# A change to a kernel

A Trainium2 kernel in raw Bass. Each change is traced through the code before it is run; then its result is given, and at the end why.

## The inputs

The reference program's inputs, by name, type and shape:

~~~text
x: float32 [6250, 96]
src: int32 [200000]
dst: int32 [200000]
edge_attr_32: float32 [200000, 32]
L0_gnn_W: float32 [96, 96]
L0_gnn_att_src: float32 [4, 24]
L0_gnn_att_dst: float32 [4, 24]
L0_gnn_gat_bias: float32 [96]
L0_gnn_proj_W: float32 [96, 96]
L0_gnn_proj_b: float32 [96]
L0_gnn_ln_g: float32 [96]
L0_gnn_ln_b: float32 [96]
L1_gnn_W1_msg: float32 [96, 96]
L1_gnn_W1_edge: float32 [32, 96]
L1_gnn_W1_root: float32 [96, 96]
L1_gnn_b1: float32 [96]
L1_gnn_W2_msg: float32 [96, 96]
L1_gnn_W2_edge: float32 [32, 96]
L1_gnn_W2_root: float32 [96, 96]
L1_gnn_b2: float32 [96]
L2_gnn_W1_l: float32 [96, 96]
L2_gnn_b1: float32 [96]
L2_gnn_W1_r: float32 [96, 96]
L2_gnn_W2_l: float32 [96, 96]
L2_gnn_b2: float32 [96]
L2_gnn_W2_r: float32 [96, 96]
L3_gnn_W1: float32 [96, 96]
L3_gnn_b1: float32 [96]
L3_gnn_W2: float32 [96, 96]
L3_gnn_b2: float32 [96]
L3_gnn_W3: float32 [96, 96]
L3_gnn_b3: float32 [96]
~~~

## The kernel

This version passes the check below. Parts that the changes do not touch are left out, as marked.

~~~python
from contextlib import ExitStack
import concourse.bass as bass
from concourse import mybir
P = 128
NODES = 6250
EDGES = 200000
DIM = 96
HEADS = 4
HDIM = DIM // HEADS
EDGE_DIM = 32
NB = -(-NODES // P)
NPAD = NB * P
# ... lines 13 to 15 left out
S = 8
T = -(-EDGES // (P * 2 * S)) * 2 * S
EPAD = P * T
ITERS = T // (2 * S)
SLOTS = 2 * ITERS
# ... lines 21 to 30 left out
GROUPS = NPAD // GN
BG = P // GN
TILES = EPAD // BF
# ... lines 34 to 39 stand in the diff
ROW_BYTES = 2 * CW
CH = 392
CHUNKS = STEPS // CH
TB_TILES = 7
assert HALF == CS * 2 * ITERS and CHUNKS * CH == STEPS and CW == CH
# ... lines 45 to 56 left out
PHASE_COLS = [W0 + HEADS, DIM] + [2 * DIM] * 4 + [DIM] * 3
# ... lines 58 to 62 left out
RING = 4
LAPS = SLOTS // RING
assert LAPS * RING == SLOTS
K9 = S + 1
AD_FIRST = 14 * S
COLUMNS_SLOT = 12
# ... lines 69 to 74 stand in the diff
        if f == phase and kind == "rows":
            return n
        n += NG
# ... lines 78 to 81 left out
def build(nc, x, src, dst, dst_before, src_tiles, dst_tiles, edge_attr, att_W, att_src, att_dst, gat_bias, proj_WT, proj_b, ln_g, ln_b,
# ... lines 83 to 85 left out
    def sb(name, shape, dt=F32):
        return ctx.enter_context(nc.sbuf_tensor(name, shape, dt))
    def sem(name):
        return ctx.enter_context(nc.semaphore(name))
# ... lines 90 to 93 left out
    counts16 = nc.dram_tensor("counts16", ((NB + 1) * P * BG, CW), BF16, kind="Internal").ap()
    counts = nc.dram_tensor("counts", ((NB + 1) * P * BG, CW), F32, kind="Internal").ap()
# ... lines 96 to 101 left out
    psX = ctx.enter_context(nc.psum_tensor("psX", [P, 1024], F32))
    psB = ctx.enter_context(nc.psum_tensor("psB", [P, 512], F32))
    weights = psB[:, 0:HEADS * K9].rearrange("p (h k) -> p h k", h=HEADS)
    X = sb("X", [P, NB, DIM])
    CG = sb("CG", [P, 4 * S * W0 + NB * DIM])
    C = CG[:, 4 * S * W0:].rearrange("p (b w) -> p b w", w=DIM)
    TB = sb("TB", [P, NB * W0])
    TB0 = TB[:, :].rearrange("p (b w) -> p b w", w=W0)
    TBW = TB[:, 0:NB * DIM].rearrange("p (b w) -> p b w", w=DIM)
    EG = sb("EG", [P, NB * W0])
# ... lines 112 to 120 left out
    BUF = sb("BUF", [P, 6 * T])
    SRC = BUF[:, 0:T].bitcast(I32)
    reset, same = BUF[:, T:2 * T], BUF[:, 2 * T:3 * T]
    BEYOND = BUF[:, 2 * T:6 * T].bitcast(BF16).rearrange("p (s n) -> p s n", s=2)
    STAGE = BUF[:, 3 * T:3 * T + 2 * 5 * CH].rearrange("p (s a k) -> p s a k", s=2, a=5)
    EA = BUF[:, 2 * T:2 * T + 4 * P].rearrange("p (s a m) -> p s a m", s=2, a=2)
    ring0 = 2 * T + 4 * P
    RHS = BUF[:, ring0:ring0 + CS * CW].bitcast(BF16).rearrange("p (j a c) -> p j a c", j=CS, a=2)
    LO = BUF[:, ring0 + CS * CW:ring0 + CS * (CW + P)].bitcast(BF16).rearrange("p (j a c) -> p j a c", j=CS, a=2)
    ring1 = ring0 + CS * (CW + P)
# ... lines 131 to 137 stand in the diff
    RHS32 = BUF[:, 0:2 * CW].rearrange("p (a c) -> p a c", a=2)
    LO32 = BUF[:, 2 * CW:2 * CW + 2 * P].rearrange("p (a c) -> p a c", a=2)
    ACC32 = BUF[:, 2 * CW + 2 * P:3 * CW + 2 * P]
    STEP = EG[:, 0:5 * HALF].rearrange("p (a k) -> p a k", a=5)
    ADDR = EG[0:1, 5 * HALF:6 * HALF].bitcast(I32)
    ROWS0 = CG[:, 0:RING * S * W0].rearrange("p (r k w) -> p r k w", r=RING, k=S)
    ROWSW = CG[:, 0:RING * S * DIM].rearrange("p (r k w) -> p r k w", r=RING, k=S)
    G = CG[:, 0:2 * S * W0].rearrange("p (s w) -> p s w", s=2)
    H = CG[:, 2 * S * W0:4 * S * W0].rearrange("p (s w) -> p s w", s=2)
    PARTS = CG[:, 0:NB * 3 * DIM // 2].bitcast(BF16).rearrange("p (b w) -> p b w", w=3 * DIM)
# ... lines 148 to 150 left out
    iota16 = sb("iota16", [P, CH], F16)
# ... lines 152 to 155 left out
    terms = sb("terms", [P, 2, HEADS, K9])
    maxima = sb("maxima", [P, 1 + HEADS * K9])
    max9 = maxima[:, 1:].rearrange("p (h k) -> p h k", k=K9)
    EX = sb("EX", [P, 2, 2, HEADS, K9])
    reset_heads = sb("reset_heads", [P, 2, HEADS, K9])
    WR = sb("WR", [DIM + 1, 9, 2 * DIM])
    WE = sb("WE", [P, 2, 4, DIM])
# ... lines 163 to 166 left out
    XTQ = sb("XTQ", [P, 2 * GB * P])
    XT = XTQ[0:DIM + 1, 0:2 * GB * P].rearrange("k (j m) -> k j m", j=2)
    STG = sb("STG", [P, 2 * GB * DIM])
    state_cols = [STG[:, 0:SW * K9].rearrange("p (c k) -> p c k", k=K9), XTQ[:, 0:SW * K9].rearrange("p (c k) -> p c k", k=K9)]
    state_flat = [STG[:, 0:SW * K9], XTQ[:, 0:SW * K9]]
    max_cols = [STG[:, 0:DIM * K9].rearrange("p (c k) -> p c k", k=K9), XTQ[:, 0:DIM * K9].rearrange("p (c k) -> p c k", k=K9)]
# ... lines 173 to 176 left out
    reset_cols = reset_flat.rearrange("p (c k) -> p c k", k=K9)
# ... lines 178 to 181 left out
    ones = sb("ones", [P, P])
# ... lines 183 to 228 left out
    RAW_T = BUF[:, 3 * T:3 * T + TB_TILES * BF].bitcast(I32)
# ... lines 230 to 233 left out
    TILE_PARTS = C[:, :, :].rearrange("p b d -> p (b d)")[:, 0:4 * TB_TILES * BF // 2].bitcast(BF16).rearrange(
# ... lines 235 to 240 left out
    BELOW = EG[:, 2 * GB * RUN:3 * GB * RUN].rearrange("p (j r) -> p j r", j=GB)
    KEY = EG[0:NB, 3600:3600 + 2 * P].bitcast(I32).rearrange("p (a m) -> p a m", a=2)
    SHIFT = SEL16[:, 0:4 * P].bitcast(F32).rearrange("p (a m) -> p a m", a=2)
# ... lines 244 to 253 stand in the diff
    consts_made = sem("consts_made")
    filled = sem("filled")
    weights_made = sem("weights_made")
# ... lines 257 to 280 left out
    ad_made = sem("ad_made")
    ad_stored = sem("ad_stored")
    ad_scattered = sem("ad_scattered")
# ... lines 284 to 290 stand in the diff
    ends8_loaded = sem("ends8_loaded")
    before_ready = sem("before_ready")
    before_used = sem("before_used")
# ... lines 294 to 303 left out
    onehot_ready = sem("onehot_ready")
    counted = sem("counted")
    acc_ready = sem("acc_ready")
    flushed = [sem(f"flushed{j}") for j in range(CS)]
# ... lines 308 to 324 left out
    eterm_used = sem("eterm_used")
    scanned = sem("scanned")
    pass_begun = sem("pass_begun")
    resets_ready = sem("resets_ready")
    scales_made = sem("scales_made")
    scales_ready = sem("scales_ready")
# ... lines 331 to 337 stand in the diff
    normed = sem("normed")
    sqrt_in = sem("sqrt_in")
    sqrt_done = sem("sqrt_done")
# ... lines 341 to 343 left out
    dve_step = sem("dve_step")
# ... lines 345 to 362 left out
    input_loads += [(WE[c * EDGE_DIM:(c + 1) * EDGE_DIM, m, c, :], w) for m, w in enumerate((m1_edge, m2_edge)) for c in range(4)]
# ... lines 364 to 371 left out
    def load_blocks(eng, name, n, exact16):
        half = slice(0, BLOCK // 2) if name == "sp" else slice(BLOCK // 2, BLOCK)
        def load(i, j):
            B = n * NB + j
# ... lines 376 to 389 left out
    def _(pool):
# ... lines 391 to 407 left out
        def gather_slot(u, tab, rows_in):
            for k in range(S):
                pool.indirect_dma_start(
                    out=rows_in[:, u % RING, k, :], out_offset=None, in_=tab,
                    in_offset=bass.IndirectOffsetOnAxis(ap=SRC[:, u * S + k:u * S + k + 1], axis=0)).then_inc(
# ... lines 413 to 444 left out
        for q in range(GATHER_PASSES):
# ... lines 446 to 450 left out
            for r in range(RING):
                pool.wait_ge(hist_stored[r], 16 * LAPS * (q + 1))
# ... lines 453 to 455 left out
            if q in MAX_PASSES:
                for j in range(CS):
                    pool.wait_ge(flushed[j], 16 + 16 * (MAX_PASSES.index(q) + 1) * 2 * ITERS)
# ... lines 459 to 466 left out
    def _(sp):
# ... lines 468 to 473 left out
        sp.dma_start(ad_starts.rearrange("(p a t) h -> p a (t h)", p=P, a=HEADS),
                     H[:, :, :].rearrange("p s w -> p (s w)")[:, 0:T].unsqueeze(1).broadcast_to([P, HEADS, T])
# ... lines 476 to 484 left out
        def edge_pass(q):
            if q in MAX_PASSES:
                m = MAX_PASSES.index(q)
                if m == 0:
                    for c in range(2):
                        sp.wait_ge(stage_stored[c], 32)
# ... lines 491 to 497 stand in the diff
                sp.dma_start(ADDR, step_rows[:, m * HALF:(m + 1) * HALF]).then_inc(steps_loaded, 16)
                if m == 0:
                    sp.wait_ge(acc_zeroed, 1)
                    for j in range(CS):
                        sp.dma_start(counts16[TRASH + j:TRASH + j + P * BG - BG + 1:BG, :], ACC[:, j, :]).then_inc(flushed[j], 16)
                sp.wait_ge(steps_loaded, 32 * (m + 1))
# ... lines 504 to 510 stand in the diff
                if q in MAX_PASSES:
# ... lines 512 to 518 stand in the diff
        sp.dma_start(ad_nodes.rearrange("(b p) h -> p b h", p=P), ADN[:, :, :]).then_inc(ad_stored, 16)
        for a, tiles in enumerate((src_tiles, dst_tiles)):
            sp.dma_start(RAW[:, a, :].rearrange("p (b m) -> p b m", b=TB_TILES),
                         tiles.rearrange("(b p) m -> p b m", p=P)).then_inc(tiles_loaded, 16)
# ... lines 523 to 541 left out
        for j in range(CS):
            sp.wait_ge(flushed[j], 16 + 16 * 2 * 2 * ITERS)
# ... lines 544 to 546 left out
        with sp.If(flag == 1):
            for m in range(2):
                if m:
                    sp.wait_ge(again_flushed, 16 * HALF + 16)
                sp.dma_start(STEP, step_cols[:, :, m * HALF:(m + 1) * HALF]).then_inc(again_steps_loaded, 16)
                sp.dma_start(ADDR, step_rows[:, m * HALF:(m + 1) * HALF]).then_inc(again_steps_loaded, 16)
                sp.wait_ge(again_steps_loaded, 32 * (m + 1))
                with sp.Fori(0, HALF) as k:
                    sp.wait_ge(again_acc, k + (m * HALF + 1))
                    sp.sem_inc(turn["sp"], 1)
# ... lines 557 to 578 left out
    def _(pe):
        def node_phase(f):
            cols = PHASE_COLS[f]
            base = out_group_base(f, "rows")
            rowsrc = X if f in (ATT, MAX1, MEAN1, GCN1) else C if f in (PROJ, MAX2) else EGW
            bias = f in (PROJ, MAX1, MAX2, MEAN1, MEAN2)
            depth = DIM + 1 if bias else DIM
            def transpose_group(g):
# ... lines 587 to 589 left out
                elif g:
                    pe.wait_ge(xt_copied, g)
                for k in range(GB):
                    mm = pe.transpose(psX[0:DIM, k * P:(k + 1) * P], rowsrc[:, g * GB + k, :], ident[:, :])
                mm.then_inc(transposed, 1)
            def multiply_group(g):
                pe.wait_ge(xt_copied, f * NG + g + 1)
                pe.wait_ge(out_used, g + (base + 1))
                for k in range(GB):
                    mm = pe.matmul(OUTG[:, k, 0:cols], XT[0:depth, g % 2, k * P:(k + 1) * P], WR[0:depth, f, 0:cols],
                                   start=True, stop=f != PROJ)
                    if f == PROJ:
                        mm = pe.matmul(OUTG[:, k, 0:cols], ident[:, :], X[:, g * GB + k, :], start=False, stop=True)
                mm.then_inc(out_ready, 1)
# ... lines 604 to 615 left out
        def edge_terms(q):
            m = MAX_PASSES.index(q)
            pe.wait_ge(out_used, out_group_base({1: MAX1, 2: MAX2}[q], "carry") + 1)
# ... lines 619 to 637 stand in the diff
                sums = psM[B % 3]
                pe.wait_ge(sums_used, i * 3 + (B + 1))
                pe.sem_inc(turn["pe"], 1)
                pe.wait_ge(block_loaded[B % 3], i * 32 + 32 * (B // 3 + 1))
                pe.sem_inc(turn["pe"], 1)
                if not exact16:
                    pe.matmul(sums[:, 0:3 * DIM], ident[:, :], NOUGHT, start=True, stop=False, skip_group_check=True)
                for b in range(NB):
                    if first and b % GB == 0:
                        pe.wait_ge(parts_made, n * NG + b // GB + 1)
                    if exact16:
                        mm = pe.matmul(sums[:, 0:3 * DIM], CNT16[:, B % 3, b:b + NB * (P - 1) + 1:NB], PARTS[:, b, :],
                                       start=b == 0, stop=b == NB - 1, skip_group_check=True)
                    else:
                        mm = pe.matmul(sums[:, 0:DIM], CNT[:, b:b + NB * (P - 1) + 1:NB], TBW[:, b, :],
                                       start=False, stop=b == NB - 1, skip_group_check=True)
                mm.then_inc(sums_ready, 1)
# ... lines 655 to 660 left out
        def count_and_sum_again():
            for m in range(2):
                with pe.Fori(0, HALF) as k:
                    pe.wait_ge(again_hot, k * 4 + 4 * (m * HALF + 1))
                    pe.sem_inc(turn["pe"], 1)
                    pe.matmul(psA[:, 0:CW], LO[:, 0, 0, :], RHS[:, 0, 0, :], start=True, stop=False)
                    pe.matmul(psA[:, 0:CW], LO[:, 0, 1, :], RHS[:, 0, 1, :], start=False, stop=True).then_inc(again_counted, 1)
            pe.wait_ge(again_acc, STEPS)
            with pe.Fori(0, NB) as b:
# ... lines 670 to 674 left out
                for h in range(NB):
                    mm = pe.matmul(psA[:, 0:DIM], CNT[:, h:h + NB * (P - 1) + 1:NB], TBW[:, h, :],
                                   start=False, stop=h == NB - 1, skip_group_check=True)
                mm.then_inc(again_used, 1)
        small = [0]
        def carries(f, q):
# ... lines 681 to 684 left out
            if q == 0:
                pe.transpose(psA[0:SW, 0:P], F0[:, 0:SW], ident[:, :])
                pe.transpose(psA[0:SW, P:2 * P], F0[:, W0:W0 + SW], ident[:, :]).then_inc(small_done, 1)
                wait_small()
                pe.transpose(psB[:, 0:SW], QT[:, 2, :], ident[0:SW, 0:SW])
                pe.transpose(psB[:, P:P + SW], QT[:, 0, :], ident[0:SW, 0:SW]).then_inc(small_done, 1)
            else:
                pe.transpose(psA[0:DIM, 0:P], ROWSW[:, RING - 1, S - 1, :], ident[:, :]).then_inc(small_done, 1)
                wait_small()
                pe.transpose(psB[:, 0:DIM], QT[0:DIM, 0, :], ident[0:DIM, 0:DIM]).then_inc(small_done, 1)
# ... lines 695 to 697 left out
            with pe.Fori(0, NG) as g:
                pe.wait_ge(out_used, g + (base + 1))
                pe.sem_inc(turn["pe"], 1)
                for j in range(GB):
                    for a in range(3):
                        mm = pe.matmul(OUTG[:, j, 0:width], SEL16[:, bass.ds(g * (GB * P) + j * P, P)],
                                       Q_PARTS[:, a, 0:width], start=a == 0, stop=a == 2)
                mm.then_inc(out_ready, 1)
        def step_columns():
            hots = 0
            for c in range(CHUNKS):
# ... lines 709 to 715 left out
                for n, b in enumerate(blocks):
                    hots += 1
                    pe.wait_ge(hot_ready, hots)
                    hot = TILE_HOT[:, n, :]
                    for h in range(2):
# ... lines 721 to 723 left out
                        mm = pe.matmul(STEP_PS[:, 2 + h, :], TILE_PARTS[:, 3, b, h, :], hot,
                                       start=b == blocks[0], stop=b == blocks[-1])
                    mm.then_inc(hot_used, 1)
# ... lines 727 to 729 left out
        def add_sample(j, last):
            for b in range(NB):
                mm = pe.matmul(psA[:, b:b + 1], BEYOND[:, j, b * P:(b + 1) * P], ones_b[:, 0:1], start=False, stop=last,
                               skip_group_check=True)
            mm.then_inc(beyond_added, 1)
# ... lines 735 to 748 left out
        pe.matmul(psB[:, 0:NB], SHIFT[:, 1, :], start_next[:, 1:NB + 1], start=False, stop=True).then_inc(small_done, 1)
        small[0] += 1
        pe.wait_ge(small_ready, small[0])
        pe.matmul(psA[0:W0, 0:P], ones[:, 0:W0], wdiag[:, :], start=True, stop=True).then_inc(small_done, 1)
        small[0] += 1
        pe.wait_ge(small_ready, small[0])
        for b in range(NB):
            mm = pe.matmul(psB[:, b:b + 1], SEL16[:, b * P:(b + 1) * P], ones_b[:, 0:1], start=True, stop=True)
        mm.then_inc(small_done, 1)
# ... lines 758 to 760 left out
        for f in (MAX1, MAX2, MEAN1, MEAN2, GCN1, GCN2, GCN3):
# ... lines 762 to 766 left out
            else:
                n = q - GATHER_PASSES
                if n == 0:
# ... lines 770 to 772 left out
                    pe.transpose(psO[0:1, 0:P], most_all[:, :], ident[:, :]).then_inc(small_done, 1)
# ... lines 774 to 784 left out
    def _(act):
        def rows_transposed(f, g):
# ... lines 787 to 789 left out
            if f == PROJ:
                nc.scalar.activation(XT[0:DIM, g % 2, :], psX[0:DIM, 0:GB * P], ACT.Identity,
                                     bias=gbT[:, 0:1]).then_inc(xt_copied, 1)
            else:
                nc.scalar.copy(XT[0:DIM, g % 2, :], psX[0:DIM, 0:GB * P]).then_inc(xt_copied, 1)
        def root_rows(f, g):
            act.wait_ge(table_made, PASS_OF_PHASE[f] * NG + g + 1)
            nc.scalar.copy(R[:, g * GB:(g + 1) * GB, :], OUTG[:, :, DIM:2 * DIM]).then_inc(out_used, 1)
        def node_phase(f, first=0):
# ... lines 799 to 804 left out
        def attention_pass():
            stored_rows = hist0.rearrange("(p t) w -> p t w", p=P)
            def head_resets(u):
                nc.scalar.copy(reset_heads[:, u % 2, :, 1:K9],
                               reset[:, u * S:(u + 1) * S].unsqueeze(1).broadcast_to([P, HEADS, S])).then_inc(resets_ready, 1)
            def rows_back(u):
                nc.scalar.copy(ROWS0[:, u % RING, :, 0:SW],
                               state_cols[u % 2][:, :, 1:K9].rearrange("p c k -> p k c")).then_inc(block_done[u % RING], 1)
            def store(u):
                act.wait_ge(block_done[u % RING], u // RING + 1)
                act.dma_start(stored_rows[:, u * S:(u + 1) * S, :], ROWS0[:, u % RING, :, :]).then_inc(hist_stored[u % RING], 16)
# ... lines 816 to 819 left out
            for u in range(SLOTS):
                if u:
                    act.wait_ge(scanned, u)
# ... lines 823 to 825 left out
                if u + 2 < SLOTS:
                    head_resets(u + 2)
                act.wait_ge(scales_made, u + 1)
                nc.scalar.copy(scales[:, :, 1:K9].rearrange("p (h w) k -> p h w k", w=HW),
                               EX[:, u % 2, 0, :, 1:K9].unsqueeze(2).broadcast_to([P, HEADS, HW, S])).then_inc(scales_ready, 1)
# ... lines 831 to 842 left out
            act.wait_ge(scanned, SLOTS)
            rows_back(SLOTS - 1)
            store(SLOTS - 1)
# ... lines 846 to 853 stand in the diff
            def store(u):
                act.wait_ge(block_done[u % RING], q * LAPS + u // RING + 1)
                act.dma_start(stored_rows[:, u * S:(u + 1) * S, :], ROWSW[:, u % RING, :, :]).then_inc(hist_stored[u % RING], 16)
            act.wait_ge(out_ready, out_group_base(f, "rows") + NG)
# ... lines 858 to 885 stand in the diff
        exps = [2 * ITERS]
        def exp(ap):
            exps[0] += 1
# ... lines 889 to 895 left out
        def deviations(blocks):
            roots[0] += 1
            act.wait_ge(sqrt_in, roots[0])
            nc.scalar.activation(stat[:, 1, blocks], stat[:, 1, blocks], ACT.Sqrt, bias=eps[:, 0:1],
                                 scale=1.0 / DIM).then_inc(sqrt_done, 1)
        def normalise(V, g, done):
            for b in range(g * GB, (g + 1) * GB):
                last = nc.scalar.activation(V[:, b, :], V[:, b, :], ACT.Identity, bias=stat[:, 0, b:b + 1], scale=stat[:, 1, b:b + 1])
            last.then_inc(done, 1)
# ... lines 905 to 918 left out
        nc.scalar.copy(SAME, same).then_inc(same_copied, 1)
# ... lines 920 to 922 left out
        def projected_rows(g):
            act.wait_ge(out_ready, out_group_base(PROJ, "rows") + g + 1)
            nc.scalar.copy(C[:, g * GB:(g + 1) * GB, :], OUTG[:, :, 0:DIM]).then_inc(out_used, 1)
# ... lines 926 to 949 left out
        for f in (MAX1, MAX2, MEAN1, MEAN2, GCN1, GCN2, GCN3):
# ... lines 951 to 964 left out
            else:
                n = PASS_OF_PHASE[f] - GATHER_PASSES
                if n == 0:
                    act.wait_ge(end_free, GATHER_PASSES)
                    for j in range(CS):
                        act.wait_ge(flushed[j], 16 + 16 * 2 * 2 * ITERS)
# ... lines 971 to 981 left out
    def _(dve):
        steps = [0, 0]
        def link(ins, behind=0):
            steps[0] += 1
            ins.then_inc(dve_step, 1)
            dve.wait_ge(dve_step, steps[1] + (steps[0] - behind))
# ... lines 988 to 991 left out
        tt = nc.vector.tensor_tensor
        ts = nc.vector.tensor_scalar
        stt = nc.vector.scalar_tensor_tensor
        nc.vector.memset(X[96:P, NB - 1, :], 0.0).then_inc(pads_zeroed, 1)
        nc.vector.memset(WE[:, :, :, :], 0.0).then_inc(pads_zeroed, 1)
# ... lines 997 to 1002 left out
        for j in range(SAMPLES):
            if j >= 2:
                dve.wait_ge(beyond_added, j - 1)
            ts(BEYOND[:, j % 2, :], NODE_IOTA, samples[:, j:j + 1], None, ALU.is_gt).then_inc(beyond_ready, 1)
# ... lines 1007 to 1010 left out
        link(ts(run_f[:, :], psA[:, 0:NB], -1.0, 0.0, ALU.add, ALU.max))
# ... lines 1012 to 1015 left out
        link(nc.vector.memset(ones[:, :], 1.0))
# ... lines 1017 to 1031 left out
        for a in range(2):
            link(tt(attp[:, a, :].rearrange("k (h w) -> k h w", w=HDIM),
                    WR[0:DIM, ATT, 0:SW].rearrange("k (h w) -> k h w", w=HW)[:, :, 0:HDIM],
                    attv[:, a, :].rearrange("k (h w) -> k h w", w=HDIM), ALU.mult))
            link(nc.vector.reduce_sum(WR[0:DIM, ATT, SW + a * HEADS:SW + (a + 1) * HEADS],
                                      attp[:, a, :].rearrange("k (h w) -> k h w", w=HDIM), AX.X))
        dve.sem_inc(weights_made, 1)
        dve.sem_inc(out_used, 1)
# ... lines 1040 to 1047 stand in the diff
            rest = EGW[:, here, :]
            link(nc.vector.tensor_copy(PARTS[:, here, 0:DIM], TBW[:, here, :]))
            link(tt(rest, TBW[:, here, :], PARTS[:, here, 0:DIM], ALU.subtract))
# ... lines 1051 to 1053 left out
        def squares(blocks):
            link(tt(mean_m2[:, blocks, :], halves[:, blocks, 1:3], halves[:, blocks, 4:6], ALU.add))
            link(tt(stat[:, 0, blocks], halves[:, blocks, 1], halves[:, blocks, 4], ALU.subtract))
            link(tt(stat[:, 0, blocks], stat[:, 0, blocks], stat[:, 0, blocks], ALU.mult))
            link(stt(stat[:, 1, blocks], stat[:, 0, blocks], DIM / 4.0, mean_m2[:, blocks, 1], ALU.mult, ALU.add))
            dve.sem_inc(sqrt_in, 1)
        def scales_of(blocks):
# ... lines 1061 to 1063 left out
            link(stt(stat[:, 0, blocks], mean_m2[:, blocks, 0], -0.5, stat[:, 1, blocks], ALU.mult, ALU.mult))
            dve.sem_inc(scales_known, 1)
        def take_rows(f, g):
            here = slice(g * GB, (g + 1) * GB)
            dve.wait_ge(out_ready, g + (out_group_base(f, "rows") + 1))
            if f in PASS_OF_PHASE:
                if f in (GCN1, GCN2, GCN3):
                    tt(TBW[:, here, :], OUTG[:, :, 0:DIM], dis[:, here].unsqueeze(2).broadcast_to([P, GB, DIM]),
                       ALU.mult).then_inc(table_made, 1)
                else:
                    ts(TBW[:, here, :], OUTG[:, :, 0:DIM], 1.0, None, ALU.mult).then_inc(table_made, 1)
# ... lines 1075 to 1090 left out
        for g in range(NG):
# ... lines 1092 to 1095 left out
            ts(ADN[:, here, :], OUTG[:, :, W0:W0 + HEADS], 1.0, None, ALU.mult).then_inc(out_used, 1)
# ... lines 1097 to 1125 left out
        def groups_before(c):
# ... lines 1127 to 1129 left out
            for col in range(GB):
                ts(BEFORE[:, col, :], iota16[:, :], tile_ends[:, c, col:col + 1], None, ALU.is_ge).then_inc(before_ready, 1)
        hots = [0]
        def pick_tiles(c):
# ... lines 1134 to 1136 left out
            for n, b in enumerate(tile_blocks(c)):
                ts(TILE_HOT[:, n, :], TK, node_f[:, b:b + 1], None, ALU.is_equal).then_inc(hot_ready, 1)
                hots[0] += 1
        def take_columns(c):
            group = group_of_steps(c)
            dve.wait_ge(hot_used, hots[0])
            if c >= 2:
                dve.wait_ge(stage_stored[c % 2], 16)
            for h in range(2):
                stt(STAGE[:, c % 2, h, :], group, -float(CW), STEP_PS[:, h, :], ALU.mult, ALU.add).then_inc(cols_taken, 1)
# ... lines 1147 to 1247 left out
        def step(ins):
            steps[0] += 1
            ins.then_inc(dve_step, 1)
        def attention_pass():
            def logits(u):
# ... lines 1253 to 1255 left out
                dve.wait_ge(gathered[r], 16 * S * (u // RING + 1))
                link(tt(z.rearrange("p h k -> p k h"), ROWS0[:, r, :, SW:W0], AD[:, here, :], ALU.add))
                step(stt(z, z, 0.2, z, ALU.mult, ALU.max))
                dve.wait_ge(resets_ready, u + 1)
                dve.wait_ge(dve_step, steps[0])
# ... lines 1261 to 1265 left out
                tt(EX[:, b, :, :, :].rearrange("p a h k -> p a (h k)"), terms[:, :, :, :].rearrange("p a h k -> p a (h k)"),
                   maxima[:, 1:].unsqueeze(1).broadcast_to([P, 2, HEADS * K9]), ALU.subtract).then_inc(exp_in, 1)
# ... lines 1268 to 1270 left out
            def states(u):
                r, b = u % RING, u % 2
                if u >= 2:
                    dve.wait_ge(block_done[(u - 2) % RING], (u - 2) // RING + 1)
                dve.wait_ge(exp_done, u + 1)
                step(tt(state_cols[b][:, :, 1:K9].rearrange("p (h w) k -> p h w k", w=HW),
                        ROWS0[:, r, :, 0:SW].rearrange("p k (h w) -> p h w k", w=HW),
                        weights[:, :, 1:K9].unsqueeze(2).broadcast_to([P, HEADS, HW, S]), ALU.mult))
                if u:
                    dve.wait_ge(scanned, u)
                step(nc.vector.tensor_copy(state_cols[b][:, :, 0:1], state_cols[1 - b][:, :, S:K9]))
                dve.wait_ge(scales_ready, u + 1)
                dve.wait_ge(dve_step, steps[0])
                nc.vector.tensor_tensor_scan(out=state_flat[b], data0=scales_flat, data1=state_flat[b], initial=0.0,
                                             op0=ALU.mult, op1=ALU.add).then_inc(scanned, 1)
            link(nc.vector.memset(scales[:, :, 0:1], 0.0))
            link(nc.vector.memset(state_cols[1][:, :, S:K9], 0.0))
            dve.sem_inc(pass_begun, 1)
            logits(0)
            for u in range(SLOTS):
                if u + 1 < SLOTS:
# ... lines 1292 to 1296 left out
                elif 0 <= piece < 2 * TABLE_ITERS + NG:
                    add_offset(piece - 2 * TABLE_ITERS)
        def running_pass(q):
            m = MAX_PASSES.index(q)
            dve.sem_inc(steps_wanted, 1)
            if m == 0:
                for c in range(2):
                    dve.wait_ge(stage_stored[c], 32)
                nc.vector.memset(ACC, 0.0).then_inc(acc_zeroed, 1)
            link(nc.vector.memset(reset_cols[:, :, 0:1], -BIG))
# ... lines 1307 to 1344 stand in the diff
                    columns = max_flat[b][:, c * half:(c + 1) * half]
# ... lines 1346 to 1358 stand in the diff
            link(tt(Q_REST[:, 0:w], Q[:, 0:w], Q_PARTS[:, 0, 0:w], ALU.subtract))
            link(nc.vector.tensor_copy(Q_PARTS[:, 1, 0:w], Q_REST[:, 0:w]))
            link(tt(Q_PARTS[:, 2, 0:w], Q_REST[:, 0:w], Q_PARTS[:, 1, 0:w], ALU.subtract))
        def carries(f, q):
            base = out_group_base(f, "carry")
            if q == 0:
                dve.wait_ge(scanned, SLOTS)
                link(nc.vector.tensor_copy(F0[:, 0:SW].unsqueeze(2), state_cols[1][:, :, S:K9]))
                link(nc.vector.tensor_copy(F0[:, W0:W0 + SW].rearrange("p (h w) -> p h w", w=HW),
                                           max9[:, :, S:K9].broadcast_to([P, HEADS, HW])))
                dve.wait_ge(block_done[RING - 1], LAPS)
                small_sent()
                small_got()
                link(nc.vector.tensor_tensor_scan(out=QT[:, 0, :], data0=wneg[0:SW, :], data1=psA[0:SW, P:2 * P],
# ... lines 1373 to 1376 left out
                link(tt(QT[:, 3, :], psA[0:SW, P:2 * P], QT[:, 0, :], ALU.subtract))
                dve.sem_inc(exp_in, 2)
                dve.wait_ge(exp_done, 2 * ITERS + 2)
                link(tt(QT[:, 3, :], QT[:, 3, :], psA[0:SW, 0:P], ALU.mult))
                link(nc.vector.tensor_tensor_scan(out=QT[:, 2, :], data0=QT[:, 1, :], data1=QT[:, 3, :],
                                                  initial=0.0, op0=ALU.mult, op1=ALU.add))
                small_sent()
                small_got()
                link(nc.vector.tensor_copy(Q[:, 0:SW], psB[:, 0:SW]))
                link(nc.vector.tensor_copy(Q[:, SW:W0], psB[:, P:P + SW:HW]))
# ... lines 1387 to 1412 left out
        def finish_maxima(f, q, g):
# ... lines 1414 to 1422 left out
            else:
# ... lines 1424 to 1427 left out
                dve.wait_ge(dve_step, steps[0])
# ... lines 1429 to 1444 left out
        def sum_by_counts(f, n):
            def see_block(j):
                B = n * NB + j
# ... lines 1448 to 1450 left out
            def take_block(j):
                B = n * NB + j
# ... lines 1453 to 1477 left out
            if n == 0:
# ... lines 1479 to 1485 left out
                with dve.If(flag == 1):
                    nc.vector.memset(ACC32, 0.0).then_inc(again_step, 1)
                    dve.wait_ge(again_step, 1)
                    for m in range(2):
                        dve.wait_ge(again_steps_loaded, 32 * (m + 1))
                        with dve.Fori(0, HALF) as k:
                            dve.wait_ge(again_flushed, k * 16 + 16 * (m * HALF + 1))
                            dve.sem_inc(turn["dve"], 1)
                            column = bass.ds(k, 1)
                            for a in range(2):
                                ts(RHS[:, 0, a, :], iota16[:, :], STEP[:, a, column], None, ALU.is_equal).then_inc(again_hot, 1)
                                ts(LO[:, 0, a, :], iota16[:, 0:P], STEP[:, 2 + a, column], None, ALU.is_equal).then_inc(again_hot, 1)
                            dve.wait_ge(again_counted, k + (m * HALF + 1))
                            dve.sem_inc(turn["dve"], 1)
                            stt(ACC32, ACC32, STEP[:, 4, column], psA[:, 0:CW], ALU.mult, ALU.add).then_inc(again_acc, 1)
# ... lines 1501 to 1503 left out
                    with dve.Fori(0, NB) as b:
# ... lines 1505 to 1508 left out
                        sum_of_parts(psA, part.rearrange("p a w -> p (a w)")).then_inc(again_step, 1)
# ... lines 1510 to 1527 left out
        for r in range(RING):
            dve.wait_ge(hist_stored[r], 16 * LAPS)
# ... lines 1530 to 1532 left out
        for g in range(NG):
# ... lines 1534 to 1542 left out
            dve.wait_ge(exp_done, 2 * ITERS + 3 + g)
# ... lines 1544 to 1556 left out
        dve.wait_ge(dve_step, steps[0])
        squares(slice(0, NB))
        scales_of(slice(0, NB))
        for g in range(NG):
# ... lines 1561 to 1566 left out
            dve.wait_ge(dve_step, steps[0])
# ... lines 1568 to 1633 left out
~~~

## The check

Each version is built for the chip and then run in the instruction-level simulator with its race detector on. The run must end, and the outputs must be finite and agree with the reference within bounds. A version can fail by a data race, a semaphore race, a deadlock, NaN or inf, wrong values, a read of memory that it has not written, or a refusal by the build. The simulator fills memory that was never written with NaN and refuses most reads of bytes that still belong to an earlier tile.

## Change 1, to the kernel above

~~~diff
--- before.py
+++ after.py
@@ -34,6 +34,7 @@
 STEPS = TILES + GROUPS
 CS = 4
 HALF = STEPS // 2
+PAIRS = HALF // 2
 CW = GN * NB
 BLOCK = BG * CW
 TRASH = NB * P * BG
@@ -69,6 +70,8 @@
 PIECES_FROM = 4
 SPLIT_BITS, SPLIT_MULT, SPLIT_SHIFT = 5, 2675, 17
 assert all(((e >> SPLIT_BITS) * SPLIT_MULT) >> SPLIT_SHIFT == e // T for e in range(EPAD + 1))
+EDGE_PIECES = (((0, 0, 4 * DIM), (1, 0, 512 - 4 * DIM), (1, 512 - 4 * DIM, 8 * DIM - 512)),
+               ((0, 0, 1024 - 8 * DIM), (0, 1024 - 8 * DIM, 12 * DIM - 1024), (1, 0, 4 * DIM)))
 def out_group_base(phase, kind):
     n = 0
     for f in range(9):
@@ -131,7 +134,8 @@
     ACC = BUF[:, ring1:ring1 + CS * CW // 2].bitcast(BF16).rearrange("p (j c) -> p j c", j=CS)
     ring2 = ring1 + CS * CW // 2
     LOW = BUF[:, ring2:ring2 + 2 * CS * P].bitcast(BF16).rearrange("p (s j a c) -> p s j a c", s=2, j=CS, a=2)
-    FAR = BUF[:, ring2 + 2 * CS * P:ring2 + 3 * CS * P].bitcast(BF16).rearrange("p (j a c) -> p j a c", j=CS, a=2)
+    FAR1 = BUF[:, ring2 + 2 * CS * P:ring2 + 3 * CS * P].bitcast(BF16).rearrange("p (j a c) -> p j a c", j=CS, a=2)
+    FAR = [FAR1, LO]
     CNT16 = BUF[:, :].bitcast(BF16).rearrange("p (r c) -> p r c", r=3)
     CNT = BUF[:, 0:BLOCK]
     NOUGHT = BUF[:, BLOCK:BLOCK + 3 * DIM]
@@ -244,10 +248,10 @@
     psO = ctx.enter_context(nc.psum_tensor("psO", [P, 2048], F32))
     psA = ctx.enter_context(nc.psum_tensor("psA", [P, 512], F32))
     OUTG = psO[:, 0:GB * OUT_COLS].rearrange("p (j c) -> p j c", c=OUT_COLS)
-    ETERM = psO[:, :].rearrange("p (s b c) -> p s b c", s=2, b=2)
+    ETERM = psO[:, 0:2 * S * DIM].rearrange("p (s k c) -> p s k c", s=2, k=S)
     psM = [psA, psB, psX]
     SAME = psO[:, 0:T]
-    step_sums = [psA[:, 0:CW], psB[:, 0:CW], psX[:, 512:512 + CW]]
+    step_sums = [psA[:, 0:CW], psB[:, 0:CW], psX[:, 512:512 + CW], psO[:, 1536:1536 + CW]]
     STEP_PS = psO[:, :].rearrange("p (a k) -> p a k", a=4)[:, :, 0:CH]
     inputs_loaded = sem("inputs_loaded")
     pads_zeroed = sem("pads_zeroed")
@@ -284,7 +288,7 @@
     ad_loaded = sem("ad_loaded")
     ad_first = sem("ad_first")
     same_copied = sem("same_copied")
-    low_far = sem("low_far")
+    resets_first = sem("resets_first")
     low_ready = sem("low_ready")
     gathered = [sem(f"gathered{r}") for r in range(RING)]
     tiles_loaded = sem("tiles_loaded")
@@ -331,7 +335,6 @@
     block_done = [sem(f"block_done{r}") for r in range(RING)]
     hist_stored = [sem(f"hist_stored{r}") for r in range(RING)]
     ea_loaded = [sem("ea_loaded0"), sem("ea_loaded1")]
-    eterm_ready = [sem("eterm_ready0"), sem("eterm_ready1")]
     exp_in = sem("exp_in")
     exp_done = sem("exp_done")
     scales_known = sem("scales_known")
@@ -491,7 +494,7 @@
                     sp.wait_ge(step_row_stored, 16)
                 for s in range(2):
                     if q == MAX_PASSES[1]:
-                        sp.wait_ge(eterm_ready[s], ITERS)
+                        sp.wait_ge(counted, PAIRS)
                     sp.dma_start(EA[:, s, :, :], ea[:, 2 * s:2 * s + 2, :]).then_inc(ea_loaded[s], 16)
                 sp.wait_ge(steps_wanted, m + 1)
                 sp.dma_start(STEP, step_cols[:, :, m * HALF:(m + 1) * HALF]).then_inc(steps_loaded, 16)
@@ -504,7 +507,8 @@
             def flush(u):
                 _, starts_at = nc.values_load_multi_w_load_instructions(ADDR[0:1, u * CS:(u + 1) * CS], [mybir.EngineType.SP])
                 for j in range(CS):
-                    sp.wait_ge(acc_ready, m * HALF + u * CS + j + 3)
+                    if j % 2 == 0:
+                        sp.wait_ge(acc_ready, m * PAIRS + 2 * u + j // 2 + 1)
                     sp.dma_start(bass.AP(bytes16, starts_at[j], [[BG * ROW_BYTES, P], [1, ROW_BYTES]]),
                                  ACC[:, j, :].bitcast(U8)).then_inc(flushed[j], 16)
             for u in range(SLOTS):
@@ -512,7 +516,7 @@
                     flush(u)
                 if q in MAX_PASSES and u + 2 < SLOTS:
                     s = u % 2
-                    sp.wait_ge(eterm_ready[s], u // 2 + m * ITERS + 1)
+                    sp.wait_ge(counted, m * PAIRS + 2 * u + 1)
                     sp.dma_start(EA[:, s, :, :], ea[:, 2 * (u + 2):2 * (u + 3), :]).then_inc(ea_loaded[s], 16)
         store_table(0)
         sp.wait_ge(ad_made, 1)
@@ -619,19 +623,18 @@
             for u in range(SLOTS):
                 s = u % 2
                 pe.wait_ge(ea_loaded[s], 16 * (m * ITERS + u // 2 + 1))
-                for a in range(2):
-                    mm = pe.matmul(ETERM[:, s, a, 0:4 * DIM], EA[:, s, a, :], WE[:, m, :, :].rearrange("k c d -> k (c d)"),
-                                   start=True, stop=True)
-                mm.then_inc(eterm_ready[s], 1)
-                for j in range(CS):
-                    k = m * HALF + u * CS + j
-                    sums = step_sums[k % 3]
-                    if j == 0:
-                        pe.wait_ge(low_ready, m * SLOTS + u + 1)
-                    pe.wait_ge(onehot_ready, k + 1)
-                    pe.matmul(sums, LOW[:, s, j, 0, :], RHS[:, j, 0, :], start=True, stop=False)
-                    pe.matmul(sums, LOW[:, s, j, 1, :], RHS[:, j, 1, :], start=False, stop=True).then_inc(counted, 1)
-            pe.wait_ge(acc_ready, (m + 1) * HALF + 2)
+                for a, first, cols in EDGE_PIECES[s]:
+                    at = (2 * s + a) * 4 * DIM + first
+                    pe.matmul(psO[:, at:at + cols], EA[:, s, a, :],
+                              WE[:, m, :, :].rearrange("k c d -> k (c d)")[:, first:first + cols], start=True, stop=True)
+                pe.wait_ge(low_ready, m * (SLOTS + 1) + u + 2)
+                for h in range(2):
+                    pe.wait_ge(onehot_ready, m * PAIRS + 2 * u + h + 1)
+                    for j in (2 * h, 2 * h + 1):
+                        pe.matmul(step_sums[j], LOW[:, s, j, 0, :], RHS[:, j, 0, :], start=True, stop=False)
+                        mm = pe.matmul(step_sums[j], LOW[:, s, j, 1, :], RHS[:, j, 1, :], start=False, stop=True)
+                    mm.then_inc(counted, 1)
+            pe.wait_ge(acc_ready, (m + 1) * PAIRS)
         def sum_by_counts(n, exact16):
             def sum_block(i, j, first):
                 B = n * NB + j
@@ -846,8 +849,8 @@
         def running_pass(f, q):
             stored_rows = hist.rearrange("(p t) w -> p t w", p=P)
             def column_resets(u):
-                nc.scalar.copy(reset_cols[:, :, 1:K9],
-                               reset[:, u * S:(u + 1) * S].unsqueeze(1).broadcast_to([P, DIM // 2, S])).then_inc(resets_ready, 1)
+                return nc.scalar.copy(reset_cols[:, :, 1:K9],
+                                      reset[:, u * S:(u + 1) * S].unsqueeze(1).broadcast_to([P, DIM // 2, S]))
             def rows_back(u):
                 nc.scalar.copy(ROWSW[:, u % RING, :, :],
                                max_cols[u % 2][:, :, 1:K9].rearrange("p c k -> p k c")).then_inc(block_done[u % RING], 1)
@@ -858,28 +861,35 @@
             act.wait_ge(pass_begun, q + 1)
             m = MAX_PASSES.index(q)
             act.wait_ge(steps_loaded, 32 * (m + 1))
-            def low_one_hots(u):
-                if u >= 2:
-                    act.wait_ge(counted, m * HALF + (u - 1) * CS + 1)
-                if u or m:
-                    act.wait_ge(low_ready, m * SLOTS + u)
+            hots = m * (SLOTS + 1)
+            def low_squares(u):
                 for j in range(CS):
                     for a in range(2):
-                        far = nc.scalar.activation(FAR[:, j, a, :], iota16[:, 0:P], ACT.Square,
+                        far = nc.scalar.activation(FAR[u % 2][:, j, a, :], iota16[:, 0:P], ACT.Square,
                                                    bias=STEP[:, 2 + a, u * CS + j:u * CS + j + 1], scale=-1.0)
-                far.then_inc(low_far, 1)
-                act.wait_ge(low_far, m * SLOTS + u + 1)
-                nc.scalar.activation(LOW[:, u % 2, :, :, :], FAR, ACT.Relu, bias=ones[:, 0:1], scale=-1.0).then_inc(low_ready, 1)
+                far.then_inc(low_ready, 1)
+            def low_one_hots(u):
+                act.wait_ge(low_ready, hots + u + 1)
+                if u >= 2:
+                    act.wait_ge(counted, m * PAIRS + 2 * (u - 1))
+                return nc.scalar.activation(LOW[:, u % 2, :, :, :], FAR[u % 2], ACT.Relu, bias=ones[:, 0:1], scale=-1.0)
+            low_squares(0)
             low_one_hots(0)
+            low_squares(1)
             for u in range(SLOTS):
                 if u:
                     act.wait_ge(scanned, q * SLOTS + u)
-                column_resets(u)
-                if u:
+                if u == 0:
+                    column_resets(0).then_inc(resets_first, 1)
+                else:
+                    column_resets(u)
                     rows_back(u - 1)
                     store(u - 1)
-                if u + 1 < SLOTS:
+                if u + 2 < SLOTS:
                     low_one_hots(u + 1)
+                    low_squares(u + 2)
+                elif u + 1 < SLOTS:
+                    low_one_hots(u + 1).then_inc(low_ready, 1)
             act.wait_ge(scanned, (q + 1) * SLOTS)
             rows_back(SLOTS - 1)
             store(SLOTS - 1)
@@ -1040,8 +1050,6 @@
         dve.sem_inc(block_seen, 3)
         dve.sem_inc(sums_used, 3)
         dve.sem_inc(sums_ready, 3)
-        dve.sem_inc(counted, 1)
-        dve.sem_inc(acc_ready, 2)
         dve.sem_inc(again_used, 1)
         dve.sem_inc(again_flushed, 16)
         def split(here, g):
@@ -1307,38 +1315,46 @@
             link(nc.vector.memset(max_cols[1][:, :, S:K9], 0.0))
             dve.sem_inc(pass_begun, 1)
             dve.wait_ge(steps_loaded, 32 * (m + 1))
-            def one_hots(n):
-                j, k = n % CS, m * HALF + n - 2
-                if n >= 2:
-                    dve.wait_ge(acc_ready, k + 2)
-                ts(RHS[:, j, 0, :], iota16[:, :], STEP[:, 0, n:n + 1], None, ALU.is_equal)
-                if n >= 2:
-                    dve.wait_ge(counted, k + 2)
-                ts(RHS[:, j, 1, :], iota16[:, :], STEP[:, 1, n:n + 1], None, ALU.is_equal).then_inc(onehot_ready, 1)
+            def one_hot(n, a):
+                return ts(RHS[:, n % CS, a, :], iota16[:, :], STEP[:, a, n:n + 1], None, ALU.is_equal)
             def accumulate(n):
-                j, k = n % CS, m * HALF + n
-                dve.wait_ge(flushed[j], 16 * (k // CS + 1))
-                stt(ACC[:, j, :], ACC[:, (j - 1) % CS, :], STEP[:, 4, n:n + 1], step_sums[k % 3], ALU.mult, ALU.add).then_inc(acc_ready, 1)
+                j = n % CS
+                return stt(ACC[:, j, :], ACC[:, (j - 1) % CS, :], STEP[:, 4, n:n + 1], step_sums[j], ALU.mult, ALU.add)
+            def flushed_before(n):
+                dve.wait_ge(flushed[n % CS], 16 * ((m * HALF + n) // CS + 1))
+            def pair(p):
+                n, done = 2 * p, m * PAIRS + p
+                if p and done > 1:
+                    dve.wait_ge(acc_ready, done - 1)
+                one_hot(n, 0)
+                one_hot(n, 1)
+                if p:
+                    flushed_before(n - 2)
+                one_hot(n + 1, 0)
+                if p:
+                    dve.wait_ge(counted, done)
+                    accumulate(n - 2)
+                    flushed_before(n - 1)
+                one_hot(n + 1, 1).then_inc(onehot_ready, 1)
+                if p:
+                    dve.wait_ge(onehot_ready, done + 1)
+                    accumulate(n - 1).then_inc(acc_ready, 1)
             for u in range(SLOTS):
-                i, s = u // 2, u % 2
                 r, b = u % RING, u % 2
-                for j in range(CS):
-                    one_hots(u * CS + j)
-                    if u * CS + j >= 2:
-                        accumulate(u * CS + j - 2)
-                    if j == 0:
-                        if u:
-                            dve.wait_ge(scanned, q * SLOTS + u)
-                        step(nc.vector.tensor_copy(max_cols[b][:, :, 0:1], max_cols[1 - b][:, :, S:K9]))
+                pair(2 * u)
+                if u:
+                    dve.wait_ge(scanned, q * SLOTS + u)
+                nc.vector.tensor_copy(max_cols[b][:, :, 0:1], max_cols[1 - b][:, :, S:K9])
+                pair(2 * u + 1)
                 if u >= 2:
                     dve.wait_ge(block_done[(u - 2) % RING], q * LAPS + (u - 2) // RING + 1)
-                dve.wait_ge(dve_step, steps[0])
-                dve.wait_ge(resets_ready, q * SLOTS + u + 1)
-                dve.wait_ge(eterm_ready[s], m * ITERS + i + 1)
                 dve.wait_ge(gathered[r], 16 * S * (q * LAPS + u // RING + 1))
-                tt(max_cols[b][:, :, 1:K9].rearrange("p c (a k) -> p c a k", a=2),
-                   ROWSW[:, r, :, :].rearrange("p (a k) c -> p c a k", a=2),
-                   ETERM[:, s, :, 0:4 * DIM].rearrange("p a (k c) -> p c a k", c=DIM), ALU.add).then_inc(eterm_used, 1)
+                tt(max_cols[b][:, :, 1:K9], ROWSW[:, r, :, :].rearrange("p k c -> p c k"),
+                   ETERM[:, u % 2, :, :].rearrange("p k c -> p c k"), ALU.add).then_inc(eterm_used, 1)
+                if u:
+                    dve.wait_ge(block_done[(u - 1) % RING], q * LAPS + (u - 1) // RING + 1)
+                else:
+                    dve.wait_ge(resets_first, m + 1)
                 dve.wait_ge(eterm_used, m * SLOTS + u + 1)
                 half = DIM // 2 * K9
                 for c in range(2):
@@ -1346,13 +1362,14 @@
                     scan = nc.vector.tensor_tensor_scan(out=columns, data0=reset_flat, data1=columns, initial=0.0,
                                                         op0=ALU.add, op1=ALU.max)
                 scan.then_inc(scanned, 1)
-            for n in range(HALF - 2, HALF):
-                dve.wait_ge(acc_ready, m * HALF + n + 2)
-                dve.wait_ge(counted, m * HALF + n + 2)
-                accumulate(n)
+            dve.wait_ge(counted, (m + 1) * PAIRS)
+            dve.wait_ge(acc_ready, (m + 1) * PAIRS - 1)
+            flushed_before(HALF - 2)
+            link(accumulate(HALF - 2))
+            flushed_before(HALF - 1)
+            accumulate(HALF - 1).then_inc(acc_ready, 1)
             dve.wait_ge(scanned, (q + 1) * SLOTS)
             dve.wait_ge(block_done[RING - 1], (q + 1) * LAPS)
-            dve.wait_ge(counted, (m + 1) * HALF + 1)
             dve.sem_inc(end_free, 1)
         def split_carries(w):
             link(nc.vector.tensor_copy(Q_PARTS[:, 0, 0:w], Q[:, 0:w]))
~~~

### Trace

1. Hunks in order. Constants: T = 98·16 = 1568, ITERS = 98, SLOTS = 196, HALF = 784, CW = 392.
- `PAIRS` = 392.
- `EDGE_PIECES`: three (a, first, cols) pieces per parity.
- `FAR` becomes `[FAR1, LO]`; `LO` is BUF[5216:5728].
- `ETERM` packs into psO[0:1536], 768 columns per parity; `step_sums` gains psO[1536:1928].
- `low_far` gives way to `resets_first`; `eterm_ready` goes.
- SP: `EA` loads wait on `counted`; `flush` waits on `acc_ready` once per pair.
- PE `edge_terms`: pieced edge matmuls, new `low_ready` and `onehot_ready` counts, `counted` once per pair.
- ACT: `column_resets` loses its increment; `low_squares` and `low_one_hots` share `low_ready`.
- DVE: the seeds of `counted` and `acc_ready` go; `pair(p)`; new waits around the `tt` and the scan; new tail.

2. Are the pieces legal and complete? `at = (2 * s + a) * 4 * DIM + first`. For s = 0: [0,384), [384,512), [512,768). For s = 1: [768,1024), [1024,1152), [1152,1536). No piece crosses a 512-column bank, and the moving slices stay inside the 384 columns of `WE`. Column k·96 + c of a parity is edge row k = 4a + chunk, which matches `ETERM[:, s, k, c]`. Each piece has `start=True, stop=True`, which clears bits and leaves data. Parity 0 occupies banks 0 and 1, parity 1 banks 1 and 2. Bank 1 now belongs to both; step 8 takes that up.

3. `step_sums[3]` lies in psO bank 3 alone, a bank the old `ETERM` also used, behind the unchanged `pe.wait_ge(out_used, ...)`. Pairs alternate between {psA, psB} and {psX bank 1, psO bank 3}. `pair(p)` for p ≥ 1 accumulates pair p−1 and lifts `acc_ready` to m·392 + p. PE rewrites the banks of pair p at pair p+2, after `onehot_ready` = p+3. `pair(p+2)` raises that value only after `dve.wait_ge(acc_ready, done - 1)` = p+1, the accumulates of pair p. Those banks are free when written.

4. Counts without the seeds. `counted` and `onehot_ready` rise by 392 a pass. `acc_ready` gets 391 from `pair(1..391)` and 1 from the tail, so 392, which `pe.wait_ge(acc_ready, (m + 1) * PAIRS)` expects. `flush(0)` waits for 1 at j = 0 and 2 at j = 2; `flush(195)` waits for 391 and 392. All are reached. `flushed_before(0)` waits for 16, the zeroing DMA; n = 783 at m = 0 waits for 16·196, the zeroing plus 195 flushes. Whether the omitted lines hold further waits on these semaphores cannot be seen.

5. Same-engine hazards on DVE. `accumulate(n - 2)` reads the `ACC` row of the previous pair, covered by the `acc_ready` wait, or by `flushed` at m = 0, p = 1. `accumulate(n - 1)` reads what `accumulate(n - 2)` wrote, behind `dve.wait_ge(onehot_ready, done + 1)` on the instruction between them. `RHS` of pair p−2 is rewritten in `pair(p)`, and `pair(p−1)` already waited for `counted` = done − 1, which includes pair p−2. The bare `tensor_copy` into column 0 precedes the `tt`, and the scan waits on `eterm_used`. The Trainium skill, "PSUM — Partial Sum Buffer", states that the VectorE and ScalarE queues are strict FIFO and that matmuls start and complete in program order. These closures lean on a later instruction's increment in that queue.

6. ACT and `low_ready`. A pass has 196 `low_squares` increments plus the final one, 197 = `SLOTS + 1`. `low_one_hots(u)` waits for hots + u + 1, the increment of `low_squares(u)`. PE waits for hots + u + 2: at u = 0 that is `low_squares(1)`, issued after `low_one_hots(0)`; at u = 195 it is 197, carried by `low_one_hots(195)`. `low_squares(u + 2)` rewrites `FAR[u % 2]` after the wait in `low_one_hots(u + 1)`, whose increment follows the reader. `LOW[:, u % 2]` is rewritten after `counted` = 2(u−1), the end of slot u−2. `LO` overlaps `STAGE` (BUF[4704:8624]), but ACT first waits on `steps_loaded`, which SP raises only after `stage_stored`. All eight (j, a) parts are written before the Relu reads them. No cycle appears: PE slot u needs ACT trip u−1, which needs `scanned` for slot u−2.

7. Waits that went with `eterm_ready` and `resets_ready`. The `tt` of slot u follows `pair(2u+1)`, which waited for `counted` = 2u+1; that increment comes after the edge matmuls of slot u, so the terms are written. SP reloads `EA[:, s]` after the same value. The bytes of parity s are rewritten at slot u+2, after `onehot_ready` = 2u+4, raised after `dve.wait_ge(eterm_used, m * SLOTS + u + 1)`. The scan waits for `resets_first` at u = 0 and otherwise for `block_done` of `rows_back(u - 1)`, issued after `column_resets(u)`. By byte address every one of these is ordered.

8. Is bank 1 of psO ordered between the DVE read of slot u and the PE write of slot u+1? Take m = 0, u = 0. The `tt` reads `ETERM[:, 0]`, columns [0,768), so bank 1 on all 128 partitions. It is issued after `pair(1)`, whose `one_hot(3, 1)` raised `onehot_ready` to 2. PE passes `pe.wait_ge(onehot_ready, ... + 2)`, runs the four h = 1 matmuls and enters u = 1. The only wait before the edge matmuls is `pe.wait_ge(ea_loaded[s], 16 * ...)` = 16 on `ea_loaded1`, a load issued at the start of the pass. The first piece then writes psO[768:1024), bank 1, all 128 partitions. The `low_ready` wait comes after the pieces. So PE has seen nothing from DVE later than `onehot_ready` = 2, which precedes the `tt`. In the other direction, the `tt` has seen `counted` = 1 and `gathered`, neither of which follows the slot 1 pieces.

9. The middle and the end. At u = 97 the `tt` reads [768,1536), and slot 98 writes [512,768), bank 1 again. Its `ea_loaded` wait traces to `counted` = 2·96 + 1, older than the `tt`. The last case is u = 194 against slot 195. PE holds no wait on `eterm_used` in the printed loop. The old layout gave each parity two whole banks, 0–1 and 2–3, so this overlap in time touched different banks. The Trainium skill, "PSUM — Partial Sum Buffer", says a TensorE write and a VectorE read on one bank × quadrant collide even at disjoint columns, and that guards must go by bank, not by address. The pair is unordered on every slot but the last, in both passes.

10. Weighing. The build should accept the operands, the counts balance, and no deadlock or unwritten read was found in the printed lines. The same-queue closures of steps 5 and 6 are a lesser risk, and they too would show as a data race. The fault that holds on every schedule is the missing order between the `tt` reading `ETERM[:, 0]` and the matmul into psO[768:1024), first met at slots 0 and 1 of the first max pass. The forecast is a PSUM bank conflict reported as a data race.

Verdict before the run: it fails with a data race (chance of passing: 17 in 100).

### Result

The version failed with a data race.

~~~text
PsumBankConflict: PSUM bank conflict (core 0): PE WRITE(psO) and the earlier DVE READ(psO) both use PSUM bank 4, partitions 0-31, and nothing orders them: the earlier instruction is DVE instruction #2482 and engine PE is only synchronized with DVE instructions through #2480.
Prior Instruction I-49306 : DVE TensorTensor wait:S[gathered0]>=6400 out=[dt.float32@STG_set+1:[[1344, 128], [9, 96], [1, 8]]] in=[dt.float32@CG_set:[[8032, 128], [1, 96], [96, 8]], dt.float32@psO_set:[[2048, 128], [1, 96], [96, 8]]] op=AluOpType.add  update:S[eterm_used]++1
Current Instruction I-24082 :  PE Matmult wait:S[ea_loaded1]>=16 out=[dt.float32@psO_set+768:[[2048, 128], [1, 256]]] in=[dt.float32@WE_set:[[768, 128], [1, 256]], dt.float32@BUF_set+3392:[[9408, 128], [1, 128]]] start_tensor_calc=True stop_tensor_calc=True tile_size=(128, 128) tile_position=(0, 0) 
~~~

## Trying a fix

Steps 8 and 9 found it: the PE write of `psO_set+768` behind `ea_loaded1` >= 16 is the slot 1 piece, and DVE #2482 is the slot 0 `tt` reading bank 4, bank 1 of psO. PE, synchronized through #2480, needs an `eterm_used` wait before the pieces.

~~~diff
--- before.py
+++ after.py
@@ -624,4 +624,6 @@
                 s = u % 2
                 pe.wait_ge(ea_loaded[s], 16 * (m * ITERS + u // 2 + 1))
+                if u:
+                    pe.wait_ge(eterm_used, m * SLOTS + u)
                 for a, first, cols in EDGE_PIECES[s]:
                     at = (2 * s + a) * 4 * DIM + first
~~~

Before slot u, PE now waits for the `tt` of slot u-1, so both parities' claims on bank 1 alternate in order. That `tt` needs only `counted` = 2u-1 of the pass, gathers and row copies, none of which needs slot u, so no cycle appears. At u = 0 the out_used wait and the previous pass's final `acc_ready` wait serve. The remaining risk is a second fault in the rewritten same-queue closures or in an omitted line; the recounted semaphores balance. Chance of passing: 83 in 100.

The patched version passed the check.

The run confirms the missing order; the patched version was not run on a chip. The patch cures the fault and gives up some overlap: two of each slot's three pieces lie outside bank 1, yet they wait too. Placing the wait directly before the bank 1 piece is another place to mend; in an odd slot that piece comes first, so there the other two would still follow the wait unless the pieces were reordered. "needs only" is too narrow: `pair(2u-1)` also has `acc_ready` and `flushed` waits, and the first `flushed` wait asks for the flush of slot u-2 once u ≥ 2.

## Why change 1 failed

The Trainium skill, "PSUM — Partial Sum Buffer", gives the rule: two engines are kept apart per bank × quadrant, whatever the columns. Before the change each parity had two whole banks of psO, so an early edge matmul met no reader there. By the same page, an overlap on a chip raises `PSUM_COLLISION` (status 1004) and mostly corrupts the read (not run).

The trace in hindsight. Step 2 spotted the shared bank, and step 8 decided the case; both hold. Step 4 left open whether left-out lines wait on the unseeded `counted` and `acc_ready`; the patched version keeps those counts and passes, so they are sound in the simulator. The lesser risk of steps 5 and 6, order taken from a later instruction's increment on the same queue, also stands in the patched version. The race detector accepts it there, which settles nothing about the chip.

To carry over. When a change packs double-buffered PSUM regions more tightly, map each buffer to its 512-column banks, and for any bank that two buffers share on the same 32-partition quadrant look for an order, direct or through other waits, between one buffer's reader and the other buffer's matmul. Order by byte address does not cover that pair.
